# A change to a kernel

A Trainium2 kernel in raw Bass. Each change is traced through the code before it is run; then its result is given, and at the end why.

## The inputs

The reference program's inputs, by name, type and shape:

~~~text
x: float32 [4, 256, 128]
ctx_1024: float32 [4, 1601, 128]
mask_Bx1xSxS2_ff0: float32 [4, 1, 256, 1601]
L0_xattn_Wq: float32 [128, 128]
L0_xattn_bq: float32 [128]
L0_xattn_Wk: float32 [128, 128]
L0_xattn_bk: float32 [128]
L0_xattn_Wv: float32 [128, 128]
L0_xattn_bv: float32 [128]
L0_xattn_Wo: float32 [128, 128]
L0_xattn_bo: float32 [128]
L0_ffn_Wp: float32 [128, 128]
L0_ffn_sim_matrix: float32 [8, 128]
L0_ffn_temperature: float32 []
L0_ffn_W1: float32 [8, 128, 512]
L0_ffn_b1: float32 [8, 512]
L0_ffn_W2: float32 [8, 512, 128]
L0_ffn_b2: float32 [8, 128]
~~~

## The kernel

This version passes the check below. Parts that the changes do not touch are left out, as marked.

~~~python
from contextlib import ExitStack
import concourse.bass as bass
from concourse import mybir
ALU = mybir.AluOpType
ACT = mybir.ActivationFunctionType
AX_X = mybir.AxisListType.X
F32 = mybir.dt.float32
BF16 = mybir.dt.bfloat16
U32 = mybir.dt.uint32
P = 128
LN_EPS = 1e-5
L2_EPS = 1e-12
MASK_SCALE = -1e9
SUM_FLOOR = 1e-36
SUM_LEAST, SUM_MOST = 1e-25, 1e30
PARTS = 3
TERMS = [(0, 0), (0, 1), (0, 2), (1, 0), (1, 1), (2, 0)]
UP_SLOTS = [14, 15, 15, 16, 17, 18, 19, 20]
GELU_SLOTS = [21, 47]
DVE_PARTS = (0,)
CHOOSE_SLOTS = [18, 19]
WEIGH_SLOT = 21
MIXED_SLOTS = [24, 25, 26, 28, 29, 30, 31, 32, 33, 34, 35, 36, 37, 38, 40, 41]
DOWN_SLOTS = [49, 50, 51, 52, 54, 55, 56, 57]
LAG = 2
def layer(nc, x, ctx_kv, mask, Wq, bq, Wk, bk, Wv, bv, Wo, bo, Wp, sim, temp, W1, b1, W2, b2, out):
    B, S, D = x.shape
    KV = ctx_kv.shape[1]
    E, _, F = W1.shape
    H = 16
    HD = D // H
    HG = 4
    PAIRS = H // 2
    PR = 2 * HD
    CROW = len(TERMS) * PR
    KROWS = CROW + PARTS
    NCH = -(-KV // P)
    KEYS = [min(P, KV - c * P) for c in range(NCH)]
    SLOTS = HG * NCH
    TT = S // P
    NT = B * TT
    FC = F // P
    EF = E * FC
    GW = D + E
    INV_SQRT_D = float(D) ** -0.5
    BANK = 512
    NK4 = -(-NCH // 4)
    NM2 = -(-NCH // 2)
    MB = 3
    before = [("bias", 0, 0)] + [("ctxT", 0, i) for i in range(NK4)] + [("kT", 0, i) for i in range(NK4)] + \
        [("xnT0", 0, i) for i in range(NT // 4)] + [("q", 0, i) for i in range(B * S // BANK)] + \
        [("shift", 0, 0)] + [("v", 0, i) for i in range(NK4)] + [("maskT", 0, i) for i in range(MB)]
    first_batch = [(i, "maskT", 0, MB + i) for i in range(NM2 - MB)] + \
        [(27, "simT", 0, 0), (29, "WpT", 0, 0), (32, "WpSim", 0, 0)]
    during = [(0, "maskT", 0, 5), (1, "v", 0, 2), (2, "maskT", 0, 6), (3, "v", 0, 3), (4, "oT", -1, 3), (5, "ctxT", 1, 0), (6, "onT", -1, 0),
              (7, "ctxT", 1, 1), (8, "wo", -1, 0), (9, "ctxT", 1, 2), (10, "ctxT", 1, 3),
              (12, "xnT", -1, 0), (14, "gate", -1, 0), (21, "kT", 1, 0), (22, "kT", 1, 1), (22, "kT", 1, 2), (23, "kT", 1, 3),
              (25, "combT", -1, 0), (18, "oT", 0, 0), (27, "b2", -1, 0), (29, "shift", 1, 0), (31, "oT", 0, 1),
              (42, "maskT", 1, 0), (43, "oT", 0, 2), (44, "maskT", 1, 1), (46, "maskT", 1, 2),
              (47, "v", 1, 0), (48, "maskT", 1, 3), (50, "maskT", 1, 4), (51, "v", 1, 1)]
    after = [("oT", B - 1, 3), ("verdict", 0, 0), ("onT", B - 1, 0), ("wo", B - 1, 0), ("xnT", B - 1, 0), ("gate", B - 1, 0),
             ("combT", B - 1, 0), ("b2", B - 1, 0)]
    SCALAR_KINDS = ("ctxT", "kT", "maskT", "onT")
    def by_act(step):
        return step[0] in SCALAR_KINDS and not (step[0] == "kT" and step[1] > 0)
    HALF = E // 2
    UPE = FC // 2
    slot_of = {}
    first_half = [("up", 0, e, i) for e in range(HALF) for i in range(UPE)]
    mixed = [("down", 0, 0, t) for t in range(TT)]
    for e in range(HALF):
        if e + 1 < HALF:
            mixed += [("down", 0, e + 1, t) for t in range(TT)]
        mixed += [("up", 1, e, i) for i in range(UPE)]
    last_half = [("down", 1, e, t) for e in range(HALF) for t in range(TT)]
    for units, slots in ((first_half, UP_SLOTS), (mixed, MIXED_SLOTS), (last_half, DOWN_SLOTS)):
        slot_of.update(zip(units, slots, strict=True))
    order = first_half + mixed + last_half
    place = {unit: n for n, unit in enumerate(order)}
    def units_in(b, slot):
        return [(b - 1 - late, unit) for late in (1, 0) if b - 1 - late >= 0
                for unit in order if slot_of[unit] == slot + late * SLOTS]
    reader = ["down" if u[0] == "down" else "pre_dve" if u[3] in DVE_PARTS else "pre_act" for u in order]
    read_with = [sum(r == reader[n] for r in reader[:n + 1]) for n in range(len(order))]
    per_batch = {r: reader.count(r) for r in ("down", "pre_dve", "pre_act")}
    def read_count(b, unit):
        return b * per_batch[reader[place[unit]]] + read_with[place[unit]]
    b2_slot = next(slot for slot, kind, _, _ in during if kind == "b2")
    downs_before_b2 = sum(u[0] == "down" and slot_of[u] < b2_slot for u in order)
    late_units = [u for u in order if slot_of[u] >= SLOTS]
    UNITS, DOWNS = len(order), per_batch["down"]
    with ExitStack() as ctx:
        def sb(name, shape, dt=F32):
            return ctx.enter_context(nc.sbuf_tensor(name, shape, dt))
        def psum(name, shape):
            return ctx.enter_context(nc.psum_tensor(name, shape, F32))
        xs = sb("xs", [P, NT, D])
        ctx_nat = sb("ctx_nat", [P, NCH, D])
        mask_nat = sb("mask_nat", [P, MB, TT, 2 * P])
        maskT = sb("maskT", [P, NCH, S])
        ctxT = sb("ctxT", [P, KV])
        kT = sb("kT", [P, KV])
        kpart = [sb(f"kpart{i}", [P, KV], BF16) for i in range(PARTS)]
        kstack_flat = sb("kstack", [KROWS, PAIRS * KV], BF16)
        kstack = kstack_flat[:, :].rearrange("r (p k) -> r p k", p=PAIRS)
        qstack = sb("qstack", [KROWS, B, PAIRS, 2, S], BF16)
        vals = sb("vals", [P, NCH, H, HD + 1])
        masked = sb("masked", [P, 2, 4 * S])
        probs = sb("probs", [P, 2, 4 * S])
        w1 = sb("w1", [P, E, F])
        w2 = sb("w2", [P, EF, D])
        wq, wk, wv, wp = (sb(n, [P, D]) for n in ("wq", "wk", "wv", "wp"))
        wo = sb("wo", [P, D])
        bv_all, bo_all = sb("bv_all", [P, D]), sb("bo_all", [P, D])
        bias_rows = sb("bias_rows", [EF + 2, D])
        bias_cols = sb("bias_cols", [P, EF + 2])
        b2_rows = sb("b2_rows", [E, D])
        sim_rows = sb("sim_rows", [E, D])
        simT = sb("simT", [P, E])
        tiny = sb("tiny", [P, 16])
        wg = sb("wg", [P, GW])
        ident = sb("ident", [P, P])
        blk = sb("blk", [P, H])
# ... lines 124 to 133 left out
        ub = sb("ub", [P, S])
        shift = sb("shift", [H, S])
        shift_part = [sb(f"shift_part{i}", [H, S], BF16) for i in range(PARTS)]
        osum = sb("osum", [P, S])
        onat = sb("onat", [P, TT, H, HD])
        onT = sb("onT", [P, S])
        xn2 = sb("xn2", [P, TT, D])
        xn2T = sb("xn2T", [P, S])
# ... lines 142 to 154 left out
        hot = sb("hot", [P, E])
        combT = sb("combT", [E, S])
        inverses = sb("inverses", [P, B * HG, TT, 4])
        fine = sb("fine", [P, 2])
        verdict = sb("verdict", [1, 4], mybir.dt.int32)
        top_score = sb("top_score", [P, 2, 8])
        top_rows = sb("top_rows", [P, 4 * S])
        hid = sb("hid", [P, HALF * FC, S])
        flat = hid[:, :, :].rearrange("p a s -> p (a s)")
        xn1 = flat[:, 0:NT * D]
# ... lines 165 to 176 left out
        def bank_of(n):
            return free[n % len(free)] if n < len(before) else misc
        def used_before(n):
            if n < len(before):
                return n - len(free) if n >= len(free) else None
            return n - 1
        def attempt(ctx, exact):
            steps = list(before)
            at_slot = {(b, slot): [] for b in range(B) for slot in range(SLOTS)}
            for b in range(B):
                own = {(kind, b + rel, part) for _, kind, rel, part in first_batch} if b == 0 else set()
                planned = (first_batch if b == 0 else []) + [s for s in during if (s[1], b + s[2], s[3]) not in own]
                if exact:
                    planned = [(0 if s[1] == "maskT" and s[2] == 0 else s[0],) + s[1:] for s in planned]
                for slot, kind, rel, part in sorted(planned):
                    if 0 <= b + rel < B and (kind, b + rel, part) not in before:
                        at_slot[b, slot].append((len(steps), kind, b + rel, part))
                        steps.append((kind, b + rel, part))
            first_after = len(steps)
            steps += after
            number = {s: n for n, s in enumerate(steps)}
            by_scalar = [sum(map(by_act, steps[:n + 1])) for n in range(len(steps))]
            by_vector = [n + 1 - by_scalar[n] for n in range(len(steps))]
            def sem(name):
                return ctx.enter_context(nc.semaphore(name + ("_exact" if exact else "")))
# ... lines 202 to 249 left out
            def wait_for_pre(engine, b, unit):
                engine.wait_ge(ffn_full, b * UNITS + place[unit] + 1)
                _, h, e, _ = unit
                if h == 1:
                    engine.wait_ge(ffn_full, b * UNITS + place["down", 0, e, TT - 1] + 1)
                elif b > 0:
                    engine.wait_ge(ffn_full, (b - 1) * UNITS + place["down", 1, e, TT - 1] + 1)
            def rows(a, rep):
                return bass.AP(a.tensor, a.offset, [[0, rep]] + [list(d) for d in a.ap])
            @block.sync
            def _(sp):
                def load_ctx(b):
                    full = (NCH - 1) * P
                    if b > 0:
                        sp.wait_ge(misc_full, number["ctxT", b - 1, NK4 - 1] + 1)
                    sp.dma_start(ctx_nat[:, 0:NCH - 1, :],
                                 ctx_kv[b, 0:full, :].rearrange("(c p) d -> p c d", p=P)).then_inc(ctx_in, 16)
                    sp.dma_start(ctx_nat[0:KEYS[-1], NCH - 1, :], ctx_kv[b, full:KV, :]).then_inc(ctx_in, 16)
                def load_mask(b, i0, i1):
                    for i in range(i0, i1):
                        n = b * NM2 + i
                        if n >= MB:
                            sp.wait_ge(misc_full, number["maskT", (n - MB) // NM2, (n - MB) % NM2] + 1)
                        k0, k1 = 2 * i * P, min(2 * (i + 1) * P, KV)
                        sp.dma_start(mask_nat[:, n % MB, :, 0:k1 - k0],
                                     mask[b, 0].rearrange("(t p) k -> p t k", p=P)[:, :, k0:k1]).then_inc(mask_in[n % MB], 16)
                def stack_keys(b, hg):
                    sp.wait_ge(ksplit_done, b + 1)
                    if b > 0:
                        sp.wait_ge(scored, (b - 1) * SLOTS + (hg + 1) * NCH)
                    for pair in (2 * hg, 2 * hg + 1):
                        for t, (kp, _) in enumerate(TERMS):
                            sp.dma_start(kstack[t * PR:(t + 1) * PR, pair, :],
                                         kpart[kp][pair * PR:(pair + 1) * PR, :]).then_inc(ks_in[hg], 16)
                def place_shift(b):
                    sp.wait_ge(shift_ready, b + 1)
                    for i in range(PARTS):
                        sp.dma_start(qstack[CROW + i:CROW + i + 1, b].rearrange("o p a s -> o (p a) s"),
                                     shift_part[i][:, :]).then_inc(shift_in, 16)
# ... lines 289 to 301 left out
                for b in range(B):
                    if b == 0:
                        sp.dma_start(w1[:, :, :], W1.rearrange("e d f -> d e f")).then_inc(w1_in, 16)
                        for hg in range(HG):
                            sp.wait_ge(qs_in[hg], 16 * 2 * len(TERMS))
                        sp.dma_start(w2[:, :, :], W2.rearrange("e (c p) d -> p (e c) d", p=P)).then_inc(w2_in, 16)
                    if b + 1 < B:
# ... lines 309 to 325 left out
            def _(pool):
                chain = [0]
                def link(ins):
                    chain[0] += 1
                    ins.then_inc(pool_step, 1)
                    pool.wait_ge(pool_step, chain[0])
# ... lines 332 to 347 left out
                def split_keys(b):
                    pool.wait_ge(dve_took, by_vector[number["kT", b, NK4 - 1]])
                    if b > 0:
                        pool.wait_ge(ks_in[HG - 1], 16 * 2 * len(TERMS) * b)
                    link(nc.gpsimd.tensor_copy(kpart[0][:, :], kT[:, :]))
                    pool.wait_ge(kstat_done, b + 1)
                    link(nc.gpsimd.tensor_tensor(kT[:, :], kT[:, :], kpart[0][:, :], ALU.subtract))
                    link(nc.gpsimd.tensor_copy(kpart[1][:, :], kT[:, :]))
                    nc.gpsimd.tensor_tensor(kpart[2][:, :], kT[:, :], kpart[1][:, :],
                                            ALU.subtract).then_inc(ksplit_done, 1)
# ... lines 358 to 378 left out
            def _(pe):
                def misc_step(n, kind, b, i):
# ... lines 381 to 407 left out
                    elif kind == "kT":
                        pe.wait_ge(act_took, by_scalar[number["ctxT", b, NK4 - 1]])
                        k0, k1 = i * BANK, min((i + 1) * BANK, KV)
                        last = nc.tensor.matmul(misc[:, 0:k1 - k0], wk[:, :], ctxT[:, k0:k1], start=True, stop=True)
                    elif kind == "v":
                        if b == 0:
                            pe.wait_ge(w_in, 16 * 8)
                        pe.wait_ge(act_took, by_scalar[number["ctxT", b, NK4 - 1]])
                        for j, c in enumerate(range(4 * i, min(4 * i + 4, NCH))):
                            k = KEYS[c]
# ... lines 418 to 446 left out
                    elif kind == "onT":
                        pe.wait_ge(dve_took, by_vector[number["oT", b, HG - 1]])
                        for t in range(TT):
                            last = nc.tensor.transpose(misc[:, t * P:(t + 1) * P],
                                                       onat[:, t].rearrange("p h d -> p (h d)"), ident[:, :])
                    elif kind == "wo":
                        pe.wait_ge(act_took, by_scalar[number["onT", b, 0]])
                        for t in range(TT):
                            last = nc.tensor.matmul(misc[:, t * D:(t + 1) * D], onT[:, t * P:(t + 1) * P], wo[:, :],
                                                    start=True, stop=True)
                    elif kind == "xnT":
                        pe.wait_ge(xn2_ready, b + 1)
                        for t in range(TT):
                            last = nc.tensor.transpose(misc[:, t * P:(t + 1) * P], xn2[:, t, :], ident[:, :])
                    elif kind == "gate":
                        pe.wait_ge(dve_took, by_vector[number["xnT", b, 0]])
                        for t in range(TT):
                            last = nc.tensor.matmul(misc[:, t * GW:(t + 1) * GW], xn2T[:, t * P:(t + 1) * P], wg[:, :],
                                                    start=True, stop=True)
                    elif kind == "combT":
                        pe.wait_ge(comb_ready, b + 1)
                        for t in range(TT):
                            last = nc.tensor.transpose(misc[0:E, t * P:(t + 1) * P], comb[:, t, :], ident[:, :])
                    elif kind == "b2":
                        pe.wait_ge(dve_took, by_vector[number["combT", b, 0]])
                        for t in range(TT):
                            last = nc.tensor.matmul(misc[:, t * D:(t + 1) * D], combT[:, t * P:(t + 1) * P],
                                                    b2_rows[:, :], start=True, stop=True)
                    last.then_inc(misc_full, 1)
                def stacked(b, hg):
                    pe.wait_ge(ks_in[hg], 16 * 2 * len(TERMS) * (b + 1))
                    if b == 0:
                        pe.wait_ge(qs_in[hg], 16 * 2 * len(TERMS))
                    if hg == 0:
                        pe.wait_ge(shift_in, 16 * PARTS * (b + 1))
                def products(b, hg, ch, to):
                    k = KEYS[ch]
                    for j in range(2):
                        pair = 2 * hg + j
                        last = nc.tensor.matmul(to[0:k, j * BANK:(j + 1) * BANK],
                                                kstack[:, pair, ch * P:ch * P + k],
                                                qstack[:, b, pair].rearrange("r a s -> r (a s)"),
                                                start=True, stop=True)
                    return last
                def scores(b, hg, ch):
                    g = b * SLOTS + hg * NCH + ch
                    if ch == 0:
                        stacked(b, hg)
                    if g >= 2:
                        pe.wait_ge(masked_done, g - 1)
                    if exact and ch == 0:
                        pe.wait_ge(top_taken, b * HG + hg + 1)
                    products(b, hg, ch, score[g % 2]).then_inc(scored, 1)
# ... lines 500 to 519 left out
                def values(g):
                    b, hg, ch = g // SLOTS, g % SLOTS // NCH, g % NCH
                    if ch == 0 and g > 0:
                        pe.wait_ge(pv_taken, g // NCH)
                    pe.wait_ge(exp_done, g + 1)
                    k = KEYS[ch]
                    for j in range(4):
                        last = nc.tensor.matmul(pv[32 * j:32 * j + HD + 1, 0:S], vals[0:k, ch, 4 * hg + j, :],
                                                probs[0:k, g % 2, j * S:(j + 1) * S], start=(ch == 0),
                                                stop=(ch == NCH - 1), tile_position=(0, 32 * j))
                    last.then_inc(pv_done, 1)
                def ffn_unit(b, unit):
                    kind, h, e, part = unit
                    n = b * UNITS + place[unit]
                    if n >= 2:
                        was = order[(n - 2) % UNITS]
                        pe.wait_ge(read_out[reader[place[was]]], read_count((n - 2) // UNITS, was))
                    bank = ffn[n % 2]
                    if kind == "up":
                        if n == 0:
                            pe.wait_ge(w1_in, 16)
                        for j in range(2):
                            c = 2 * part + j
                            last = nc.tensor.matmul(bank[:, j * S:(j + 1) * S],
                                                    w1[:, h * HALF + e, c * P:(c + 1) * P], xn2T[:, :],
                                                    start=True, stop=True)
                    else:
                        if part == 0:
                            pe.wait_ge(gelu_done, (2 * b + h) * HALF + e + 1)
                        if b == 0 and h == 0 and e == 0:
                            pe.wait_ge(w2_in, 16)
                        for c in range(FC):
                            last = nc.tensor.matmul(bank[:, 0:D], hid[:, e * FC + c, part * P:(part + 1) * P],
                                                    w2[:, (h * HALF + e) * FC + c, :], start=(c == 0),
                                                    stop=(c == FC - 1))
                    last.then_inc(ffn_full, 1)
                for n, (kind, b, i) in enumerate(before):
                    misc_step(n, kind, b, i)
                    pe.wait_ge(zeroed, 1)
                pe.wait_ge(act_took, by_scalar[len(before) - 1])
                pe.wait_ge(dve_took, by_vector[len(before) - 1])
                for b in range(B):
                    for slot in range(SLOTS):
                        g = b * SLOTS + slot
                        for step in at_slot[b, slot]:
                            misc_step(*step)
                        if exact and slot % NCH == 0:
                            largest(b, slot // NCH)
                        scores(b, slot // NCH, slot % NCH)
                        if g >= LAG:
                            values(g - LAG)
                        for fb, unit in units_in(b, slot):
                            ffn_unit(fb, unit)
                for g in range(B * SLOTS - LAG, B * SLOTS):
                    values(g)
                for unit in late_units:
                    ffn_unit(B - 2, unit)
                for n in range(first_after, len(steps)):
                    misc_step(n, *steps[n])
                    if steps[n][0] == "gate":
                        for unit in first_half:
                            ffn_unit(B - 1, unit)
                for unit in mixed + last_half:
                    ffn_unit(B - 1, unit)
            @block.scalar
            def _(act):
                def misc_step(n, kind, b, i):
                    misc = bank_of(n)
                    if by_act((kind, b, i)):
                        act.wait_ge(misc_full, n + 1)
                    if kind == "ctxT":
                        if b > 0 and i == 0:
                            act.wait_ge(misc_full, number["v", b - 1, NK4 - 1] + 1)
                        k0, k1 = i * BANK, min((i + 1) * BANK, KV)
                        nc.scalar.activation(ctxT[:, k0:k1], misc[:, 0:k1 - k0], ACT.Copy).then_inc(act_took, 1)
                    elif kind == "kT" and b == 0:
                        if i == 0:
                            act.wait_ge(dve_took, 1)
                        k0, k1 = i * BANK, min((i + 1) * BANK, KV)
                        nc.scalar.activation(kT[:, k0:k1], misc[:, 0:k1 - k0], ACT.Identity,
                                             bias=bias_cols[:, EF + 1:EF + 2]).then_inc(act_took, 1)
                    elif kind == "maskT":
                        c0, c1 = 2 * i, min(2 * i + 2, NCH)
                        if b > 0:
                            act.wait_ge(masked_done, b * SLOTS - NCH + c1)
                        k = KEYS[c1 - 1]
                        nc.scalar.activation(maskT[0:k, c0:c1, :].rearrange("p c s -> p (c s)"),
                                             misc[0:k, 0:(c1 - c0) * S], ACT.Copy, scale=MASK_SCALE).then_inc(act_took, 1)
                    elif kind == "onT":
                        nc.scalar.activation(onT[:, :], misc[:, 0:S], ACT.Copy).then_inc(act_took, 1)
                    elif kind == "gate":
                        act.wait_ge(misc_full, n + 1)
                        for t in range(TT):
                            nc.scalar.activation(junk[:, :], misc[:, t * GW:t * GW + D], ACT.Square,
                                                 accum_out=sumsq[:, t:t + 1]).then_inc(sq_done, 1)
                            act.wait_ge(sq_done, b * TT + t + 1)
                def weigh(b):
                    act.wait_ge(diff_ready, b + 1)
                    nc.scalar.activation(ediff[:, :], diff[:, :], ACT.Exp).then_inc(ediff_ready, 1)
                def exps(g):
                    k = KEYS[g % NCH]
                    act.wait_ge(masked_done, g + 1)
                    if g >= 2:
                        act.wait_ge(pv_done, g - 1)
                    nc.scalar.activation(probs[0:k, g % 2, :], masked[0:k, g % 2, :], ACT.Exp).then_inc(exp_done, 1)
                def hidden(b, unit):
                    _, h, e, part = unit
                    wait_for_pre(act, b, unit)
                    for j in range(2):
                        c = e * FC + 2 * part + j
                        k = h * HALF * FC + c
                        last = nc.scalar.activation(hid[:, c, :],
                                                    ffn[(b * UNITS + place[unit]) % 2][:, j * S:(j + 1) * S],
                                                    ACT.Identity, bias=bias_cols[:, k:k + 1])
                    last.then_inc(pre_act, 1)
                def gelu(b, h, e):
                    for part in range(UPE):
                        unit = ("up", h, e, part)
                        act.wait_ge(read_out[reader[place[unit]]], read_count(b, unit))
                    layer_e = hid[:, e * FC:(e + 1) * FC, :].rearrange("p c s -> p (c s)")
                    nc.scalar.activation(layer_e, layer_e, ACT.Gelu).then_inc(gelu_done, 1)
                act.dma_start(xs[:, :, :], x.rearrange("b (t p) d -> p (b t) d", p=P)).then_inc(x_in, 16)
                act.dma_start(wq[:, :], Wq).then_inc(q_in, 16)
                for dst, src in ((wv[:, :], Wv), (bv_all[:, :], rows(bv, P)), (bo_all[:, :], rows(bo, P)),
                                 (b2_rows[:, :], b2), (sim_rows[:, :], sim), (wp[:, :], Wp), (wo[:, :], Wo),
                                 (tiny[:, 0:1], bass.AP(temp.tensor, temp.offset, [[0, P], [1, 1]]))):
                    act.dma_start(dst, src).then_inc(w_in, 16)
                for n, (kind, b, i) in enumerate(before):
                    misc_step(n, kind, b, i)
                    if kind == "kT" and i == NK4 - 1:
                        act.wait_ge(act_took, by_scalar[n])
                        nc.scalar.activation(kpart[0][:, :], kT[:, :], ACT.Copy).then_inc(kcopy_done, 1)
                    if kind == "q" and i == B * S // BANK - 1:
                        act.wait_ge(qsplit_done, 1)
                        for part in range(PARTS):
                            for a in range(2):
                                nc.scalar.activation(qhalf[part][:, :, a, :],
                                                     qpart[part].rearrange("p (b s) -> p b s", b=B), ACT.Copy,
                                                     scale=half[:, a:a + 1]).then_inc(qhalf_ready, 1)
                    if kind == "shift":
                        act.wait_ge(krest_done, 1)
                        nc.scalar.activation(kpart[1][:, :], kT[:, :], ACT.Copy).then_inc(kcopy_done, 1)
                for b in range(B):
                    for slot in range(SLOTS):
                        for step in at_slot[b, slot]:
                            misc_step(*step)
                        if b * SLOTS + slot > 0:
                            exps(b * SLOTS + slot - 1)
                        if b > 0 and slot == WEIGH_SLOT:
                            weigh(b - 1)
                        for fb, unit in units_in(b, slot):
                            if reader[place[unit]] == "pre_act":
                                hidden(fb, unit)
                        if b > 0 and slot in GELU_SLOTS:
                            for e in range(HALF):
                                gelu(b - 1, GELU_SLOTS.index(slot), e)
                exps(B * SLOTS - 1)
                for n in range(first_after, len(steps)):
                    misc_step(n, *steps[n])
                weigh(B - 1)
                for h, units in enumerate((first_half, mixed)):
                    for unit in units:
                        if reader[place[unit]] == "pre_act":
                            hidden(B - 1, unit)
                            gelu(B - 1, unit[1], unit[2])
            @block.vector
            def _(dve):
                chain = [0]
                def link(ins):
                    chain[0] += 1
                    ins.then_inc(dve_step, 1)
                    dve.wait_ge(dve_step, chain[0])
                def moments_of(tile, n):
                    link(nc.vector.bn_stats(stats[:, n, :], tile))
                    link(nc.vector.bn_aggr(moments[:, n, :], stats[:, n, :]))
                def split_keys_first():
                    dve.wait_ge(kcopy_done, 1)
                    dve.wait_ge(kstat_done, 1)
                    nc.vector.tensor_tensor(kT[:, :], kT[:, :], kpart[0][:, :], ALU.subtract).then_inc(krest_done, 1)
                    bound(0)
                    dve.wait_ge(kcopy_done, 2)
                    nc.vector.tensor_tensor(kpart[2][:, :], kT[:, :], kpart[1][:, :],
                                            ALU.subtract).then_inc(ksplit_done, 1)
                def key_extremes(b):
                    last_step = number["kT", b, NK4 - 1]
                    if b == 0:
                        dve.wait_ge(act_took, by_scalar[last_step])
                    else:
                        dve.wait_ge(dve_took, by_vector[last_step])
                    nc.vector.tensor_reduce(kmax[:, :], kT[:, :], AX_X, ALU.max,
                                            apply_absolute_value=True).then_inc(kstat_done, 1)
                def bound(b):
                    dve.wait_ge(kstat_done, b + 1)
                    link(nc.vector.tensor_scalar(ub[:, :], qs[:, b * S:(b + 1) * S], kmax[:, :], None, ALU.mult))
                    nc.vector.scalar_tensor_tensor(out=ub[:, :], in0=ub[:, :], scalar=-1.0, in1=ub[:, :],
                                                   op0=ALU.mult, op1=ALU.max).then_inc(ub_ready, 1)
                def misc_step(n, kind, b, i):
# ... lines 717 to 719 left out
                    dve.wait_ge(misc_full, n + 1)
                    if kind == "verdict":
                        nc.vector.tensor_reduce(fine[0:1, 1:2], misc[0:1, 0:P], AX_X, ALU.min).then_inc(dve_took, 1)
                        dve.wait_ge(dve_took, by_vector[n])
                        link(nc.vector.tensor_scalar(verdict[:, 0:1], fine[0:1, 1:2], 0.5, None, ALU.is_lt))
                    elif kind == "bias":
                        nc.vector.tensor_copy(bias_cols[:, :], misc[:, 0:EF + 2]).then_inc(dve_took, 1)
# ... lines 727 to 740 left out
                    elif kind == "v":
                        c0, c1 = 4 * i, min(4 * i + 4, NCH)
                        k = KEYS[c1 - 1]
                        w = c1 - c0
                        bvv = bv_all[0:k, :].rearrange("p (h d) -> p h d", d=HD)
                        bvv = bass.AP(bvv.tensor, bvv.offset, [list(bvv.ap[0]), [0, w]] + [list(d) for d in bvv.ap[1:]])
                        nc.vector.tensor_tensor(vals[0:k, c0:c1, :, 0:HD],
                                                misc[0:k, 0:w * D].rearrange("p (c h d) -> p c h d", c=w, d=HD),
                                                bvv, ALU.add).then_inc(dve_took, 1)
                    elif kind == "shift":
                        if b > 0:
                            dve.wait_ge(shift_in, 16 * PARTS * b)
                        if exact:
                            nc.vector.memset(shift[:, :], 0.0).then_inc(dve_took, 1)
                        else:
                            nc.vector.tensor_copy(shift[:, :], misc[0:H, 0:S]).then_inc(dve_took, 1)
                        dve.wait_ge(dve_took, by_vector[n])
                        link(nc.vector.tensor_copy(shift_part[0][:, :], shift[:, :]))
                        link(nc.vector.tensor_tensor(shift[:, :], shift[:, :], shift_part[0][:, :], ALU.subtract))
                        link(nc.vector.tensor_copy(shift_part[1][:, :], shift[:, :]))
                        nc.vector.tensor_tensor(shift_part[2][:, :], shift[:, :], shift_part[1][:, :],
                                                ALU.subtract).then_inc(shift_ready, 1)
                    elif kind == "kT":
                        if i == 0:
                            dve.wait_ge(ksplit_done, b)
                        k0, k1 = i * BANK, min((i + 1) * BANK, KV)
                        nc.vector.tensor_scalar(kT[:, k0:k1], misc[:, 0:k1 - k0], bias_cols[:, EF + 1:EF + 2], None,
                                                ALU.add).then_inc(dve_took, 1)
                    elif kind == "simT":
# ... lines 770 to 772 left out
                    elif kind == "WpSim":
                        nc.vector.tensor_copy(wg[:, D:GW], misc[:, 0:E]).then_inc(dve_took, 1)
                    elif kind == "oT":
                        o = misc[:, 0:S].rearrange("p (t r) -> p t r", r=32)
                        inv = inverses[:, b * HG + i]
                        flat_inv = inv.rearrange("p t j -> p (t j)")
                        link(nc.vector.tensor_scalar(flat_inv, o[:, :, HD], SUM_FLOOR, None, ALU.max))
                        link(nc.vector.reciprocal(flat_inv, flat_inv))
                        if i == 0 and b > 0:
                            dve.wait_ge(misc_full, number["onT", b - 1, 0] + 1)
                        r = bass.AP(inv.tensor, inv.offset, [list(d) for d in inv.ap] + [[0, HD]])
                        nc.vector.tensor_tensor(onat[:, :, 4 * i:4 * i + 4, :],
                                                misc[:, 0:S].rearrange("p (t j r) -> p t j r", t=TT, r=32)[:, :, :, 0:HD],
                                                r, ALU.mult).then_inc(dve_took, 1)
                    elif kind == "wo":
                        at = slice(b * TT, (b + 1) * TT)
                        nc.vector.tensor_tensor(xs[:, at, :], xs[:, at, :],
# ... lines 790 to 803 left out
                    elif kind == "combT":
                        nc.vector.tensor_copy(combT[:, :], misc[0:E, 0:S]).then_inc(dve_took, 1)
                    elif kind == "b2":
                        at = slice(b * TT, (b + 1) * TT)
# ... lines 808 to 813 left out
                def normalise(b):
                    dve.wait_ge(rstd_ready, b + 2)
                    for t in range(TT):
                        last = nc.vector.tensor_scalar(xn2[:, t, :], xs[:, b * TT + t, :], moments[:, t, 0:1],
                                                       rstd[:, t:t + 1], ALU.subtract, ALU.mult)
                        if t < TT - 1:
                            link(last)
                    last.then_inc(xn2_ready, 1)
                def choose(b, t):
                    if t == 0:
                        dve.wait_ge(rnorm_ready, b + 1)
                    link(nc.vector.tensor_scalar(gsc[:, t, :], graw[:, t, :], rnorm[:, t:t + 1], tiny[:, 1:2],
                                                 ALU.mult, ALU.mult))
                    link(nc.vector.max(top[:, t, :], gsc[:, t, :]))
                    link(nc.vector.max_index(topi[:, t, :], top[:, t, :], gsc[:, t, :]))
                    if t == TT - 1:
                        link(nc.vector.tensor_copy(topf[:, :, :], topi[:, :, :]))
                        nc.vector.tensor_tensor(diff[:, :], top[:, :, 1], top[:, :, 0],
                                                ALU.subtract).then_inc(diff_ready, 1)
                def combine(b):
                    dve.wait_ge(ediff_ready, b + 1)
                    link(nc.vector.tensor_scalar(den[:, :], ediff[:, :], 1.0, None, ALU.add))
                    link(nc.vector.reciprocal(p1[:, :], den[:, :]))
                    link(nc.vector.tensor_tensor(p2[:, :], ediff[:, :], p1[:, :], ALU.mult))
                    for t in range(TT):
                        link(nc.vector.tensor_scalar(hot[:, :], iota8[:, :], topf[:, t, 0:1], p1[:, t:t + 1],
                                                     ALU.is_equal, ALU.mult))
                        link(nc.vector.tensor_scalar(comb[:, t, :], iota8[:, :], topf[:, t, 1:2], p2[:, t:t + 1],
                                                     ALU.is_equal, ALU.mult))
                        link(nc.vector.tensor_tensor(comb[:, t, :], comb[:, t, :], hot[:, :], ALU.add))
                    dve.sem_inc(comb_ready, 1)
                def norm_sim():
                    link(nc.vector.reciprocal(tiny[:, 1:2], tiny[:, 0:1]))
                    link(nc.vector.tensor_tensor(junk[0:E, :], sim_rows[:, :], sim_rows[:, :], ALU.mult))
                    link(nc.vector.tensor_reduce(tiny[0:E, 4:5], junk[0:E, :], AX_X, ALU.add))
                    nc.vector.tensor_scalar(tiny[0:E, 2:3], tiny[0:E, 4:5], L2_EPS ** 2, None,
                                            ALU.max).then_inc(sq_pool, 1)
                    bov = bass.AP(bo_all[:, :].tensor, bo_all[:, :].offset,
                                  [list(bo_all[:, :].ap[0]), [0, NT], [1, D]])
                    dve.wait_ge(xn1_ready, NT)
                    link(nc.vector.tensor_tensor(xs[:, :, :], xs[:, :, :], bov, ALU.add))
                def scale_sim():
                    dve.wait_ge(rsim_ready, 1)
                    nc.vector.tensor_scalar(sim_rows[:, :], sim_rows[:, :], tiny[0:E, 3:4], None,
                                            ALU.mult).then_inc(sn_ready, 1)
                def masked_scores(scores, half_, ch):
                    k = KEYS[ch]
                    m = maskT[0:k, ch, :]
                    m4 = bass.AP(m.tensor, m.offset, [list(m.ap[0]), [0, 4], list(m.ap[1])])
                    return nc.vector.tensor_tensor(masked[0:k, half_, :].rearrange("p (h s) -> p h s", h=4),
                                                   scores[0:k, :].rearrange("p (h s) -> p h s", h=4), m4, ALU.add)
                def judge():
                    flat_inv = inverses[:, :, :, :].rearrange("p g t j -> p (g t j)")
                    link(nc.vector.tensor_scalar(top_rows[:, 0:B * HG * TT * 4], flat_inv, 1.0 / SUM_LEAST, None, ALU.is_lt))
                    link(nc.vector.tensor_scalar(flat_inv, flat_inv, 1.0 / SUM_MOST, None, ALU.is_gt))
                    link(nc.vector.tensor_tensor(flat_inv, flat_inv, top_rows[:, 0:B * HG * TT * 4], ALU.min))
                    nc.vector.tensor_reduce(fine[:, 0:1], flat_inv, AX_X, ALU.min).then_inc(fine_ready, 1)
                def add_mask(g):
                    b, ch = g // SLOTS, g % NCH
                    k = KEYS[ch]
                    dve.wait_ge(scored, g + 1)
                    if g % SLOTS < NCH:
                        dve.wait_ge(act_took, by_scalar[number["maskT", b, ch // 2]])
                    if g >= 2:
                        dve.wait_ge(exp_done, g - 1)
# ... lines 879 to 884 left out
                def largest(b, hg):
                    hgn = b * HG + hg
                    if hg == 0:
                        dve.wait_ge(act_took, by_scalar[number["maskT", b, NM2 - 1]])
                    if hgn > 0:
                        dve.wait_ge(exp_done, hgn * NCH)
                    for ch in range(NCH):
# ... lines 892 to 896 left out
                        turned = score[1][:, :].rearrange("p (j k) -> p j k", k=P)[:, :, 0:k]
                        link(nc.vector.tensor_reduce(top_score[:, min(ch, 1), :], turned, AX_X, ALU.max))
                        if ch > 0:
                            link(nc.vector.tensor_tensor(top_score[:, 0, :], top_score[:, 0, :], top_score[:, 1, :],
# ... lines 901 to 909 left out
                def take_values(hgn):
                    dve.wait_ge(pv_done, (hgn + 1) * NCH)
                    if hgn > 0:
                        dve.wait_ge(misc_full, number["oT", (hgn - 1) // HG, (hgn - 1) % HG] + 1)
                    nc.vector.tensor_copy(osum[:, :], pv[:, 0:S]).then_inc(pv_taken, 1)
                def hidden(b, unit):
                    _, h, e, part = unit
                    wait_for_pre(dve, b, unit)
                    k = (h * HALF + e) * FC + 2 * part
                    bias = bias_cols[:, k:k + 2]
                    bias = bass.AP(bias.tensor, bias.offset, [list(d) for d in bias.ap] + [[0, S]])
                    nc.vector.tensor_tensor(hid[:, e * FC + 2 * part:e * FC + 2 * part + 2, :],
                                            ffn[(b * UNITS + place[unit]) % 2][:, :].rearrange(
                                                "p (c s) -> p c s", c=2), bias, ALU.add).then_inc(pre_dve, 1)
                def take_down(b, unit):
# ... lines 925 to 928 left out
                    if b == B - 1 or taken >= b * DOWNS + downs_before_b2:
                        dve.wait_ge(dve_took, by_vector[number["b2", b, 0]])
                    if taken > 0:
                        dve.wait_ge(down_taken, taken)
                    n2 = b * TT + t
                    g_e = h * HALF + e
                    nc.vector.scalar_tensor_tensor(out=xs[:, n2, :], in0=ffn[n % 2][:, 0:D],
                                                   scalar=comb[:, t, g_e:g_e + 1], in1=xs[:, n2, :],
                                                   op0=ALU.mult, op1=ALU.add).then_inc(down_taken, 1)
                def take_unit(b, unit):
                    if reader[place[unit]] == "down":
                        take_down(b, unit)
                    elif reader[place[unit]] == "pre_dve":
                        hidden(b, unit)
                    if unit == order[-1]:
                        dve.wait_ge(down_taken, (b + 1) * DOWNS)
                        dve.sem_inc(result_ready, 1)
# ... lines 946 to 956 left out
                nc.vector.tensor_scalar(var_eps[:, :], moments[:, :, 1], LN_EPS, None, ALU.add).then_inc(ve_ready, 1)
                misc_step(0, *steps[0])
                dve.wait_ge(consts, 3)
                link(nc.vector.tensor_scalar(negblk[:, :], blk[:, :], -1.0, None, ALU.mult))
# ... lines 961 to 964 left out
                for n in range(NT):
                    nc.vector.tensor_scalar(xn1[:, n * D:(n + 1) * D], xs[:, n, :], moments[:, n, 0:1],
                                            rstd[:, n:n + 1], ALU.subtract, ALU.mult).then_inc(xn1_ready, 1)
                for n, (kind, b, i) in enumerate(before):
                    if kind == "shift":
                        key_extremes(0)
                        split_keys_first()
                    if kind == "v" and i == 0:
                        dve.wait_ge(w_in, 16 * 8)
                    if n > 0:
                        misc_step(n, kind, b, i)
                dve.wait_ge(consts, 4)
                for b in range(B):
                    for slot in range(SLOTS):
                        g = b * SLOTS + slot
                        if slot % NCH == LAG and g > LAG:
                            take_values(g // NCH - 1)
                        for step in at_slot[b, slot]:
                            misc_step(*step)
                        if exact and slot % NCH == 0:
                            largest(b, slot // NCH)
                        add_mask(g)
                        if b == 0 and slot == 12:
                            norm_sim()
                        if b == 0 and slot == 25:
                            scale_sim()
                        if b + 1 < B and slot == 24:
                            key_extremes(b + 1)
                            bound(b + 1)
                        if b > 0:
                            if slot == 10:
                                normalise(b - 1)
                            if slot in CHOOSE_SLOTS:
                                choose(b - 1, CHOOSE_SLOTS.index(slot))
                            if slot == WEIGH_SLOT:
                                combine(b - 1)
                        for fb, unit in units_in(b, slot):
                            take_unit(fb, unit)
                take_values(B * HG - 1)
                for unit in late_units:
                    take_unit(B - 2, unit)
                for n in range(first_after, len(steps)):
                    if steps[n][0] == "verdict":
                        judge()
                    if steps[n][0] == "xnT":
                        normalise(B - 1)
                    if steps[n][0] == "combT":
                        for t in range(TT):
                            choose(B - 1, t)
                        for unit in first_half:
                            if reader[place[unit]] == "pre_dve":
                                hidden(B - 1, unit)
                        combine(B - 1)
                    misc_step(n, *steps[n])
                for unit in mixed + last_half:
                    take_unit(B - 1, unit)
        with ExitStack() as own:
            attempt(own, False)
        redo = nc.values_load(verdict[0:1, 0:1], min_val=0, max_val=1)
        with nc.If(redo != 0):
            with ExitStack() as own:
                attempt(own, True)
_INS = ["x", "ctx_1024", "mask_Bx1xSxS2_ff0", "L0_xattn_Wq", "L0_xattn_bq", "L0_xattn_Wk", "L0_xattn_bk",
        "L0_xattn_Wv", "L0_xattn_bv", "L0_xattn_Wo", "L0_xattn_bo", "L0_ffn_Wp", "L0_ffn_sim_matrix",
        "L0_ffn_temperature", "L0_ffn_W1", "L0_ffn_b1", "L0_ffn_W2", "L0_ffn_b2"]
def kernel(**inputs):
    import numpy as _np
    import concourse.bacc as _bacc
    from concourse import mybir as _mybir
    from concourse.bass_utils import run_bass_kernel_spmd as _run
    nc = _bacc.Bacc("TRN2", target_bir_lowering=False, num_devices=1)
    arrays, args = {}, []
    for name in _INS:
        a = _np.ascontiguousarray(inputs[name])
        if a.ndim == 0:
            a = a.reshape(1)
        arrays[f"in_{name}_dram"] = a
        args.append(nc.dram_tensor(f"in_{name}_dram", a.shape, _mybir.dt.from_np(a.dtype), kind="ExternalInput").ap())
    shape = inputs["x"].shape
    args.append(nc.dram_tensor("out_0_dram", shape, _mybir.dt.float32, kind="ExternalOutput").ap())
    layer(nc, *args)
    r = _run(nc, [arrays], core_ids=[0])
    return r.results[0]["out_0_dram"]
~~~

## The check

Each version is built for the chip and then run in the instruction-level simulator with its race detector on. The run must end, and the outputs must be finite and agree with the reference within bounds. A version can fail by a data race, a semaphore race, a deadlock, NaN or inf, wrong values, a read of memory that it has not written, or a refusal by the build. The simulator fills memory that was never written with NaN and refuses most reads of bytes that still belong to an earlier tile.

## Change 1, to the kernel above

~~~diff
--- before.py
+++ after.py
@@ -16,12 +16,12 @@
 PARTS = 3
 TERMS = [(0, 0), (0, 1), (0, 2), (1, 0), (1, 1), (2, 0)]
 UP_SLOTS = [14, 15, 15, 16, 17, 18, 19, 20]
-GELU_SLOTS = [21, 47]
+GELU_SLOTS = [21, 54]
 DVE_PARTS = (0,)
 CHOOSE_SLOTS = [18, 19]
 WEIGH_SLOT = 21
-MIXED_SLOTS = [24, 25, 26, 28, 29, 30, 31, 32, 33, 34, 35, 36, 37, 38, 40, 41]
-DOWN_SLOTS = [49, 50, 51, 52, 54, 55, 56, 57]
+MIXED_SLOTS = [24, 26, 28, 30, 32, 33, 34, 35, 36, 38, 39, 40, 41, 43, 45, 47]
+DOWN_SLOTS = [56, 57, 58, 59, 60, 61, 62, 63]
 LAG = 2
 def layer(nc, x, ctx_kv, mask, Wq, bq, Wk, bk, Wv, bv, Wo, bo, Wp, sim, temp, W1, b1, W2, b2, out):
     B, S, D = x.shape
@@ -52,12 +52,12 @@
         [("shift", 0, 0)] + [("v", 0, i) for i in range(NK4)] + [("maskT", 0, i) for i in range(MB)]
     first_batch = [(i, "maskT", 0, MB + i) for i in range(NM2 - MB)] + \
         [(27, "simT", 0, 0), (29, "WpT", 0, 0), (32, "WpSim", 0, 0)]
-    during = [(0, "maskT", 0, 5), (1, "v", 0, 2), (2, "maskT", 0, 6), (3, "v", 0, 3), (4, "oT", -1, 3), (5, "ctxT", 1, 0), (6, "onT", -1, 0),
-              (7, "ctxT", 1, 1), (8, "wo", -1, 0), (9, "ctxT", 1, 2), (10, "ctxT", 1, 3),
-              (12, "xnT", -1, 0), (14, "gate", -1, 0), (21, "kT", 1, 0), (22, "kT", 1, 1), (22, "kT", 1, 2), (23, "kT", 1, 3),
-              (25, "combT", -1, 0), (18, "oT", 0, 0), (27, "b2", -1, 0), (29, "shift", 1, 0), (31, "oT", 0, 1),
-              (42, "maskT", 1, 0), (43, "oT", 0, 2), (44, "maskT", 1, 1), (46, "maskT", 1, 2),
-              (47, "v", 1, 0), (48, "maskT", 1, 3), (50, "maskT", 1, 4), (51, "v", 1, 1)]
+    during = [(0, "maskT", 0, 5), (2, "maskT", 0, 6), (3, "v", 0, 1), (3, "v", 0, 2), (3, "v", 0, 3), (4, "oT", -1, 3),
+              (5, "ctxT", 1, 0), (6, "onT", -1, 0), (7, "ctxT", 1, 1), (8, "wo", -1, 0), (9, "ctxT", 1, 2),
+              (10, "ctxT", 1, 3), (12, "xnT", -1, 0), (14, "gate", -1, 0), (18, "oT", 0, 0), (20, "kT", 1, 0),
+              (22, "kT", 1, 1), (22, "kT", 1, 2), (22, "kT", 1, 3), (25, "combT", -1, 0), (27, "b2", -1, 0),
+              (29, "shift", 1, 0), (31, "oT", 0, 1), (42, "maskT", 1, 0), (43, "oT", 0, 2), (44, "maskT", 1, 1),
+              (46, "maskT", 1, 2), (48, "maskT", 1, 3), (49, "v", 1, 0), (50, "maskT", 1, 4)]
     after = [("oT", B - 1, 3), ("verdict", 0, 0), ("onT", B - 1, 0), ("wo", B - 1, 0), ("xnT", B - 1, 0), ("gate", B - 1, 0),
              ("combT", B - 1, 0), ("b2", B - 1, 0)]
     SCALAR_KINDS = ("ctxT", "kT", "maskT", "onT")
@@ -670,13 +670,18 @@
                         for fb, unit in units_in(b, slot):
                             if reader[place[unit]] == "pre_act":
                                 hidden(fb, unit)
-                        if b > 0 and slot in GELU_SLOTS:
-                            for e in range(HALF):
-                                gelu(b - 1, GELU_SLOTS.index(slot), e)
+                        for h, gelu_slot in enumerate(GELU_SLOTS):
+                            fb = b - 1 - gelu_slot // SLOTS
+                            if slot == gelu_slot % SLOTS and fb >= 0:
+                                for e in range(HALF):
+                                    gelu(fb, h, e)
                 exps(B * SLOTS - 1)
                 for n in range(first_after, len(steps)):
                     misc_step(n, *steps[n])
                 weigh(B - 1)
+                if GELU_SLOTS[1] >= SLOTS:
+                    for e in range(HALF):
+                        gelu(B - 2, 1, e)
                 for h, units in enumerate((first_half, mixed)):
                     for unit in units:
                         if reader[place[unit]] == "pre_act":
@@ -996,7 +1001,7 @@
                                 normalise(b - 1)
                             if slot in CHOOSE_SLOTS:
                                 choose(b - 1, CHOOSE_SLOTS.index(slot))
-                            if slot == WEIGH_SLOT:
+                            if slot == WEIGH_SLOT + 1:
                                 combine(b - 1)
                         for fb, unit in units_in(b, slot):
                             take_unit(fb, unit)
~~~

### Trace

1. The diff, hunk by hunk.
   - Slot tables: `GELU_SLOTS` [21,47] becomes [21,54], and `MIXED_SLOTS` and `DOWN_SLOTS` move. These touch `hid`, the two `ffn` banks, `ffn_full`, `gelu_done`, `pre_act`, `pre_dve` and `down_taken`.
   - `during`: the `v` steps move to (3: parts 1, 2, 3 of this batch) and (49: part 0 of the next). The `kT` steps move to 20, 22, 22, 22. These touch `misc`, `vals`, `kT`, `ctxT`, `misc_full` and `dve_took`.
   - ACT loop: gelu may fall in the batch after next, with `fb = b - 1 - gelu_slot // SLOTS`.
   - ACT tail: after the `after` steps and `weigh(B - 1)`, it runs `gelu(B - 2, 1, e)`.
   - DVE loop: `combine` moves from slot 21 to slot 22.

2. Sizes. `v` has parts 0..3, so NK4=4, and `maskT` has parts 0..6, so NM2=7. This gives NCH 13 or 14. `take_values` runs at `slot % NCH == LAG`, and `("oT", 0, 2)` at 43 must follow it. With NCH=13 it runs at 41, but with NCH=14 it would run at 44. So NCH=13 and SLOTS=52. The 8, 16 and 8 slots match `strict=True` with HALF=4, UPE=2, TT=2, FC=4. New `MIXED_SLOTS` has 16 entries and `DOWN_SLOTS` has 8, so the zips hold. S=256 and `before` covers B*S in banks of 512, so B is even and at least 2.

3. Is every misc step still made once? For batch 1 on: `maskT` parts 0..4 at 42, 44, 46, 48, 50 and parts 5, 6 at 0, 2; `v` 0 at 49 and 1, 2, 3 at 3; `kT` at 20, 22, 22, 22. All parts are present. Batch 0's `v` steps are in `before` and are skipped. The `number` lookups resolve.

4. Is `vals` written in time? Part 1 covers chunks 4..7. DVE does it at slot 3, before `add_mask` of slot 4. `values` for chunk 4 waits `exp_done, g + 1`, and that exp waits `masked_done, g + 1`, from an `add_mask` queued later on DVE. The Trainium skill's VectorE queue is strict FIFO. Parts 2 and 3 (chunks 8..12) are earlier still relative to use. Part 0 at slot 49 precedes the next batch's slot 0.

5. Is `vals` overwritten too soon? Part 0 of the next batch overwrites chunks 0..3. Their last read is g offset 42, which PE issues at slot 44. The step's own matmul comes at 49, and DVE waits `misc_full, n + 1`. Chunk 12's last read is offset 51, issued at slot 1 of the next batch, while part 3 is at slot 3. MATMULs complete in program order per the Trainium skill, so this closes.

6. `ctxT` reuse: `v` part 3 is now at slot 3 and the next `ctxT` part 0 is at slot 5. ACT waits `misc_full, number["v", b - 1, NK4 - 1] + 1`, and part 3 sorts last of the three. Closed.

7. `kT` at slot 20: PE waits for `ctxT` part 3 (slot 10), and DVE waits `ksplit_done, b`. `key_extremes(b + 1)` at slot 24 follows the last part at slot 22. `ksplit_done` for the previous batch was already needed by `stack_keys` before that batch's scores. No cycle appears.

8. `combine` at 22: `choose` is at 18 and 19, ACT `weigh` is at 21, and `combT` at 25 waits `comb_ready`. The first down unit is at slot 24, after 22. The late downs (56..63) become slots 4..11 of the following batch, before that batch's `combine` rewrites `comb` at 22. `downs_before_b2` becomes 2 (slots 24 and 26), recomputed by the same formula. Closed.

9. Is `hid` safe? Late downs finish being issued at slot 11, and the next `up` units start at 14. `wait_for_pre` also waits for `down, 1, e, TT - 1` of the prior batch. The second-half pre-activations end at slot 47, and gelu comes at slot 2 of the next batch. For a middle batch, PE's first late down is at slot 4. ACT's `gelu_done` order is h=0 of batch b at slot 21 of batch b+1, h=1 at slot 2 of batch b+2, then h=0 of the next. That matches `(2 * b + h) * HALF + e + 1`.

10. Does the last trip also work? Take B-2. Its h=1 gelu would fall at slot 2 of batch index B, which the loop never reaches. With B=2, `fb = 1 - 1 - 1 = -1` skips it; with larger B the final slot 2 serves B-3. So `gelu_done` ends the main loop at (2(B-2)+1)*4, which is 4 for B=2.

11. PE after its loop: remaining `values`, then `for unit in late_units: ffn_unit(B - 2, unit)`. The late units are all eight `("down", 1, e, t)`. The first has `part == 0` and executes `pe.wait_ge(gelu_done, (2 * b + h) * HALF + e + 1)`, which is 5 for B=2. The bank wait before it concerns `up, 1, 3, 0`, read by DVE in the main loop, so PE does reach the gelu wait. Only after these units does PE run the `after` steps `oT`, `verdict`, `onT` and so on.

12. Can ACT deliver that fifth increment? After `exps(B * SLOTS - 1)`, ACT runs `misc_step` for all of `after`. `oT` and `verdict` are not by ACT. `onT` is in `SCALAR_KINDS`, so `act.wait_ge(misc_full, n + 1)` applies. PE raises that count only when it issues `onT`, which is behind its late units. The new `gelu(B - 2, 1, e)` stands after this loop and after `weigh(B - 1)`.

13. The ring is closed: PE waits for `gelu_done`, and ACT waits for `misc_full` before issuing that gelu. Could another engine break it? The only printed increment of `gelu_done` is in ACT's `gelu`, and `misc_full` is incremented only by PE's `last.then_inc(misc_full, 1)`. DVE at the same point is in `take_unit(B - 2, unit)`, waiting for those downs. In the old version gelu slot 47 was within the loop, so the late downs found it done.

14. Lines of `misc_step`, `add_mask`, `largest` and `take_down` are partly left out, but the waits of the ring are printed. The moved steps and WAR accesses above close. The tail cycle is independent of timing, for every even B. The forecast is a hang at the end of the first (non-exact) attempt: PE at `gelu_done`, ACT at `misc_full` for the last `onT`.

Verdict before the run: it deadlocks (chance of passing: 3 in 100).

### Result

The version deadlocked.

~~~text
DeadlockException: Deadlock detected!
simulate(): machine quiescent with 44 timeline(s) still parked — deadlock:
  core 0 I-3129: parked on SemWait { wait: SyncWait { sync_type: semaphore, id: 153, ant_name: Some("gelu_done"), wait_mode: sem_ge_imm, wait_value: Some(21), wait_reg: None }, receive_overhead_ns: 29 }
  core 0 I-367: parked on SemWait { wait: SyncWait { sync_type: semaphore, id: 155, ant_name: Some("result_ready"), wait_mode: sem_ge_imm, wait_value: Some(3), wait_reg: None }, receive_overhead_ns: 0 }
  core 0 I-4284: parked on SemWait { wait: SyncWait { sync_type: semaphore, id: 127, ant_name: Some("misc_full"), wait_mode: sem_ge_imm, wait_value: Some(124), wait_reg: None }, receive_overhead_ns: 8 }
[cut]
~~~

## Trying a fix

Steps 11 to 13 found this ring. With B=4, `gelu_done` 21 is PE's wait for `("down", 1, 0, 0)` of batch 2; `misc_full` 124 is ACT's wait for the final `onT`, whose `n` is 123. The cure puts the late gelu before ACT's `after` loop. The message is cut.

~~~diff
--- before.py
+++ after.py
@@ -677,10 +677,10 @@
                                     gelu(fb, h, e)
                 exps(B * SLOTS - 1)
+                if GELU_SLOTS[1] >= SLOTS:
+                    for e in range(HALF):
+                        gelu(B - 2, 1, e)
                 for n in range(first_after, len(steps)):
                     misc_step(n, *steps[n])
                 weigh(B - 1)
-                if GELU_SLOTS[1] >= SLOTS:
-                    for e in range(HALF):
-                        gelu(B - 2, 1, e)
                 for h, units in enumerate((first_half, mixed)):
                     for unit in units:
~~~

The moved gelu waits only for `pre_dve` and `pre_act` of units up to slot 47, all served in the main loops, so `gelu_done` can reach 21 and later 24 before PE's `after` steps. The last `exps` stays in front, so PE's remaining `values` are not held. Counts and order of `gelu_done` stay the same. The remaining risk is a race or a late store in left-out lines that the deadlock hid; the printed moves seem closed. Chance of passing: 88 in 100.

The patched version passed the check.

The run confirms that issuing the gelu of batch B-2 before the wait for `onT` frees both queues, and the check found no second fault behind the hang; the patched version was not run on a chip. The patch cures the fault: the same gelu is issued at another place. It adds no wait and keeps the whole change, `GELU_SLOTS` 54 included.

## Why change 1 failed

Each engine's queue takes its waits in order, so an increment that stands behind a wait cannot help to end that wait. The rule comes from the code. Before the change, gelu slot 47 lay inside the batch loop, ahead of every tail wait. The Trainium skill's page on debugging hangs names unsatisfiable semaphore waits as a cause, so a chip would hang too (not run).

The trace in hindsight. The trace's forecast was right. Steps 10 to 13 decided it, and they hold. The trace illustrated with B=2; the run had B=4, where the same formula applies, with 20 increments made before the wait. The pass of the patched version settles that the tail order was the fault. It also bears out steps 4 to 9, on the moved `v`, `kT` and `combine` and on `hid`, for the change as a whole, though no run tested any of those moves alone. No deciding step rested on left-out lines.

To carry over. When a software-pipelined unit is moved past the end of its batch, write out each engine's tail after the loop and check that the moved producer stands before every wait whose increment the consumer's engine issues only after using it.
